# A change to a kernel

A Trainium2 kernel in raw Bass for eight cores. Each change is traced through the code before it is run; then its result is given, and at the end why.

## The inputs

From the reference program:

~~~python
kernel_name = 'mk_recurrent_d1_jaxref_2048_9c1908'
def setup_inputs(seed: int = 0):
    np.random.seed(seed)
    _w = jnp.asarray
    def _L0_attn_setup():
        import jax, jax.numpy as jnp
        import numpy as np
        B, T, FEATS, HEAD = (2, 2048, 2048, 16)
        DIM_HEAD = FEATS // HEAD
        EPS = float(jnp.finfo(jnp.float32).eps)
        def _rms_norm(u, g):
            return u * jax.lax.rsqrt(jnp.mean(u * u, axis=-1, keepdims=True) + EPS) * g
        key = jax.random.key(seed)
        kx, kw = jax.random.split(key)
        x = jax.random.normal(kx, (B, T, FEATS), dtype=jnp.float32)
        W = jax.random.normal(kw, (FEATS, FEATS), dtype=jnp.float32) / np.sqrt(FEATS)
        g1 = jnp.ones((DIM_HEAD,), dtype=jnp.float32)
        g2 = jnp.ones((DIM_HEAD,), dtype=jnp.float32)
        g3 = jnp.ones((DIM_HEAD,), dtype=jnp.float32)
        return {'x': x, 'W': W, 'g1': g1, 'g2': g2, 'g3': g3}
    _L0_attn_in = _L0_attn_setup()
    def _L0_ffn_setup():
        import jax, jax.numpy as jnp
        import numpy as np
        HIDDEN = 2048
        INTER = 8192
        B, S = (4, 1024)
        def _qmatmul(x, w_int8, scale):
            y = jnp.einsum('bsh,ho->bso', x, w_int8.astype(x.dtype))
            return y * scale
        key = jax.random.key(seed)
        ks = jax.random.split(key, 7)
        x = jax.random.normal(ks[0], (B, S, HIDDEN), dtype=jnp.float32)
        w_gate = jax.random.randint(ks[1], (HIDDEN, INTER), -128, 128, dtype=jnp.int32).astype(jnp.int8)
        w_up = jax.random.randint(ks[2], (HIDDEN, INTER), -128, 128, dtype=jnp.int32).astype(jnp.int8)
        w_down = jax.random.randint(ks[3], (INTER, HIDDEN), -128, 128, dtype=jnp.int32).astype(jnp.int8)
        s_gate = jax.random.uniform(ks[4], (INTER,), dtype=jnp.float32) * 0.02 + 0.001
        s_up = jax.random.uniform(ks[5], (INTER,), dtype=jnp.float32) * 0.02 + 0.001
        s_down = jax.random.uniform(ks[6], (HIDDEN,), dtype=jnp.float32) * 0.02 + 0.001
        return {'x': x, 'w_gate': w_gate, 'w_up': w_up, 'w_down': w_down, 's_gate': s_gate, 's_up': s_up, 's_down': s_down}
    _L0_ffn_in = _L0_ffn_setup()
    _d = {
        "L0_attn_x": _L0_attn_in["x"],
        "L0_attn_W": _L0_attn_in["W"],
        "L0_attn_g1": _L0_attn_in["g1"],
        "L0_attn_g2": _L0_attn_in["g2"],
        "L0_attn_g3": _L0_attn_in["g3"],
        "L0_ffn_w_gate": _L0_ffn_in["w_gate"],
        "L0_ffn_w_up": _L0_ffn_in["w_up"],
        "L0_ffn_w_down": _L0_ffn_in["w_down"],
        "L0_ffn_s_gate": _L0_ffn_in["s_gate"],
        "L0_ffn_s_up": _L0_ffn_in["s_up"],
        "L0_ffn_s_down": _L0_ffn_in["s_down"],
    }
    _x0 = _d["L0_attn_x"]
    _d["L0_attn_x"] = jax.random.normal(jax.random.fold_in(jax.random.key(seed), 1), (4, 2048, 2048), dtype=_x0.dtype)
    del _x0
    return _d
~~~

## The kernel

This version passes the check below. Parts that the changes do not touch are left out, as marked.

~~~python
import numpy as np
import ml_dtypes
import concourse.bass as bass
import concourse.mybir as mybir
from concourse.bass_utils import run_bass_kernel_spmd
from contextlib import ExitStack
F32 = mybir.dt.float32
BF16 = mybir.dt.bfloat16
I8 = mybir.dt.int8
AF = mybir.ActivationFunctionType
AX = mybir.AxisListType
ALU = mybir.AluOpType
KB = 1024
NTB = 16
NH = 16
NT = 2048
NC = 2048
ITOT = 8192
SEMAPHORES = (
    "ident_in", "small_in", "consts_set", "gq_set",
    "x_in0", "x_in1", "x_in2", "x_in3", "x_in4", "xT_in0", "xT_in1",
    "first_in0", "first_in1", "first_gate", "first_up", "first_tanh", "first_gated", "first_fused",
    "ln_part", "ln_mean", "ln_set", "ln_rstd", "xn_set", "xn_turned", "xnT_set", "xnT_copied",
    "w_done", "w_sq", "w_red", "w_rs", "rn_set",
    "shift_max", "shift_set",
    "rnT_in0", "rnT_in1", "rnTq_set", "att_done", "exp_done",
    "cs_done", "cs_copied", "s_all", "rs_set", "sel_set", "f_high", "f_set", "f_turned", "frow_set", "f_spread", "fbc_set", "z_set", "y_done", "y_set",
    "early_gate", "early_up", "early_tanh", "early_gated", "early_fused",
    "s_done", "s_staged", "s_out0", "s_out1",
    "sd_in", "gu_done", "silu_set", "fuse_set",
    "dn_group", "dn_done", "dn_scaled", "dn_silu", "dn_gated", "dn_out",
)
def build():
    nc = bass.Bass("TRN2", target_bir_lowering=False)
    x_in = nc.dram_tensor("x_in", [NT, NC], F32, kind="ExternalInput")
    wt_in = nc.dram_tensor("wt_in", [NC, NC], F32, kind="ExternalInput")
    ws_in = nc.dram_tensor("ws_in", [NC, NC], F32, kind="ExternalInput")
    g1_in = nc.dram_tensor("g1_in", [128, 1], F32, kind="ExternalInput")
    g2_in = nc.dram_tensor("g2_in", [128, 1], F32, kind="ExternalInput")
    g3_in = nc.dram_tensor("g3_in", [128, 1], F32, kind="ExternalInput")
    wgu_in = nc.dram_tensor("wgu_in", [64, 128, 2, 16, 128], I8, kind="ExternalInput")
    wd_in = nc.dram_tensor("wd_in", [64, 128, 4, 512], I8, kind="ExternalInput")
    sg_in = nc.dram_tensor("sg_in", [128, 64], F32, kind="ExternalInput")
    su_in = nc.dram_tensor("su_in", [128, 64], F32, kind="ExternalInput")
    sd_in = nc.dram_tensor("sd_in", [1, NC], F32, kind="ExternalInput")
    id_in = nc.dram_tensor("id_in", [128, 128], BF16, kind="ExternalInput")
    out_hbm = nc.dram_tensor("out", [1024, NC], F32, kind="ExternalOutput")
    s_dram = nc.dram_tensor("s_dram", [1024, NC], BF16, kind="Internal")
    base = (nc.sbuf_base + 31) & ~31
    def sb(name, shape, dtype, off):
        return nc.alloc_sbuf_tensor_at(name, shape, dtype, offset=base + off)
    xnT_lo = sb("xnT_lo", [128, 16, 1024], BF16, 0)
    rn = sb("rn", [128, 16, 2048], BF16, 32 * KB)
    whT = sb("whT", [128, 16, 2048], BF16, 96 * KB)
    E = sb("E", [128, 24, 1024], BF16, 96 * KB)
    fuse_a = sb("fuse_a", [128, 4, 1024], BF16, 192 * KB)
    fuse_b = sb("fuse_b", [128, 2, 1024], BF16, 203 * KB)
    fuse_c = sb("fuse_c", [128, 2, 1024], BF16, 156 * KB)
    fuse_d = sb("fuse_d", [128, 56, 1024], BF16, 32 * KB)
    fuse_e = sb("fuse_e", [128, 1024], BF16, 150 * KB)
    wgu_first = [sb(f"wgu_first{i}", [128, 2, 16, 128], BF16, 80 * KB + i * 8 * KB)
                 for i in range(2)]
    wgu = [sb(f"wgu{i}", [128, 2, 16, 128], BF16, 160 * KB + i * 8 * KB) for i in range(4)]
    wdb = [sb(f"wdb{i}", [128, 4, 512], BF16, 160 * KB + i * 4 * KB) for i in range(8)]
    silu_t = [sb(f"silu_t{i}", [128, 512], F32, 144 * KB + 2 * KB * i) for i in range(2)]
    sd_bc = sb("sd_bc", [128, 2048], F32, 0)
# ... lines 67 to 69 left out
    dsl = [sb(f"dsl{i}", [128, 512], F32, 24 * KB + i * 2 * KB) for i in range(2)]
    outs_t = [sb(f"outs_t{i}", [128, 512], F32, o * KB) for i, o in enumerate((28, 30, 144, 146))]
    x_t = [sb(f"x_t{i}", [128, 2048], F32, o)
           for i, o in enumerate((160 * KB, 168 * KB, 192 * KB, 32 * KB))]
    xn_t = [sb(f"xn_t{i}", [128, 2048], BF16, 176 * KB + i * 4 * KB) for i in range(2)]
    xnT_t = [sb(f"xnT_t{i}", [128, 16, 128], BF16, 184 * KB + i * 4 * KB) for i in range(2)]
    rnT = [sb(f"rnT{i}", [128, 16, 128], BF16, 160 * KB + i * 4 * KB) for i in range(2)]
    rnTq = [sb(f"rnTq{i}", [128, 16, 128], BF16, 168 * KB + i * 4 * KB) for i in range(2)]
    f_bc = sb("f_bc", [128, 1024], F32, 144 * KB)
    sel = sb("sel", [16, 8, 128], BF16, 148 * KB)
    early_e = sb("early_e", [128, 512], F32, 152 * KB)
    early_g = sb("early_g", [128, 512], F32, 154 * KB)
    ws = [sb(f"ws{i}", [128, 2048], BF16, o * KB) for i, o in enumerate(
        (160, 164, 168, 172, 128, 132, 136, 140, 104))]
    w_sq = [sb(f"w_sq{i}", [128, 512], F32, 203 * KB + i * 2 * KB) for i in range(2)]
    s_stage = [sb(f"s_stage{i}", [128, 2048], BF16, 96 * KB + i * 4 * KB) for i in range(2)]
    sml = 200 * KB
    gv = sb("gv", [128, 4], F32, sml + 64)
    ln_part = [sb(f"ln_part{i}", [128, 4, 6], F32, sml + 640 + 128 * i) for i in range(2)]
    ln_mv = [sb(f"ln_mv{i}", [128, 2], F32, sml + 96 + 32 * i) for i in range(2)]
    ln_sb = [sb(f"ln_sb{i}", [128, 2], F32, sml + 160 + 448 * i) for i in range(2)]
    S1 = [sb(f"S1_{i}", [128, 16], F32, sml + 192 + 64 * i) for i in range(2)]
    S2 = [sb(f"S2_{i}", [128, 16], F32, sml + 320 + 64 * i) for i in range(2)]
    Sc = sb("Sc", [128, 16], F32, sml + 448)
    rS = [sb(f"rS{i}", [128, 16], F32, sml + o) for i, o in enumerate((512, 2880))]
    f_hl = sb("f_hl", [128, 16], BF16, sml + 2944)
    shift = sb("shift", [128, 2], F32, sml + 576)
    ones_c = sb("ones_c", [128, 1], BF16, sml)
    eps = sb("eps", [128, 2], F32, sml + 32)
    rmsS = [sb(f"rmsS{i}", [128, 4], F32, sml + 896 + 32 * i) for i in range(2)]
    rsv = [sb(f"rsv{i}", [128, 8], F32, sml + 960 + 32 * i) for i in range(2)]
    sgv = sb("sgv", [128, 64], F32, sml + 1024)
    suv = sb("suv", [128, 64], F32, sml + 1280)
    ident = sb("ident", [128, 128], BF16, sml + 1536)
    gr1 = sb("gr1", [128, 128], F32, sml + 1792)
    hsg = sb("hsg", [128, 16], F32, sml + 2816)
    hgu = sb("hgu", [128, 16], F32, sml + 2976)
    frow = sb("frow", [16, 128], BF16, sml + 1792)
    gr2 = sb("gr2", [128, 128], F32, sml + 2304)
    with ExitStack() as ctx:
        PS = ctx.enter_context(nc.psum_tensor("PS", [128, 4096], F32))
        sem = {n: ctx.enter_context(nc.semaphore(n)) for n in SEMAPHORES}
        x_ld = [sem["x_in0"], sem["x_in1"], sem["x_in2"], sem["x_in3"]]
        xT_ld = [sem["xT_in0"], sem["xT_in1"]]
        wt_ld = [ctx.enter_context(nc.semaphore(f"wt_in{i}")) for i in range(8)]
        ws_ld = [ctx.enter_context(nc.semaphore(f"ws_in{i}")) for i in range(16)]
        wgu_ld = [ctx.enter_context(nc.semaphore(f"wgu_in{i}")) for i in range(4)]
        wd_ld = [ctx.enter_context(nc.semaphore(f"wd_in{i}")) for i in range(8)]
        xr_ld = [ctx.enter_context(nc.semaphore(f"xr_in{i}")) for i in range(4)]
        sb_ld = [ctx.enter_context(nc.semaphore(f"sb_in{i}")) for i in range(4)]
        o_st = [ctx.enter_context(nc.semaphore(f"out_st{i}")) for i in range(4)]
        rnT_ld = [sem["rnT_in0"], sem["rnT_in1"]]
        s_st = [sem["s_out0"], sem["s_out1"]]
        block = ctx.enter_context(nc.Block())
        UNITS = ([(tb, q) for q in range(4) for tb in range(4)]
                 + [(tb, q) for tb in range(4, 14) for q in range(4)]
                 + [(14, 0), (14, 1), (15, 0), (15, 1), (14, 2), (14, 3), (15, 2), (15, 3)])
        def unit_bank(i):
            return 512 * ((i + 2) % 6)
        def x_place(tb):
            return tb if tb < 4 else tb % 2
        def x_landed(tb):
            return 16 if tb < 4 else 16 * ((tb - 4) // 2 + 2)
        def last_unit(tb):
            return max(i for i, (tile, q) in enumerate(UNITS) if tile == tb)
        def turn_bank(tb, grp):
            return (2 + 4 * (tb == 1) + grp) % 8
        SLOTS = 24
        def row_block(row):
            return (row + 8) % 16
        def slot_of(s):
            if s < 16:
                return 8 + s // 2, 8 * (s % 2)
            return s - 16, 0
        def e_slot(h, row):
            return (16 * h + row) % 24
        EARLY = 20
        Y_SLOT = (8, 9, 10, 11, 12, 13, 14, 15, 16, 17, 19, 20, 22, 23)
        FILL = (1, 1, 3, 1, 3, 3, 3, 3, 2, 2, 2, 2, 1, 1, 1, 1, 1, 1, 0, 0, 0, 0, 0, 0)
        FILL_0 = (8,) * 2 + (4,) * 15 + (3, 2, 3, 3, 2, 3, 4)
        SUMS = {17: (0,), 18: (1, 2), 19: (3,), 20: (4,), 21: (5, 6), 22: (7,)}
        def unit_in(h):
            return h + 2
        def U(e):
            return (1, 3)[e] if e < 2 else e + 2
        LATE = EARLY + 2
        def wgu_place(blk):
            return 2 + blk % 2 if blk < 11 else blk % 4
        def wgu_loads(blk):
            return sum(wgu_place(b) == wgu_place(blk) for b in range(blk + 1))
        def fuse_at(blk):
            if blk < 4:
                return fuse_a[:, blk, :]
            if blk < 6:
                return fuse_b[:, blk - 4, :]
            if blk < 8:
                return fuse_c[:, blk - 6, :]
            if blk == 10:
                return fuse_e[:, :]
            return fuse_d[:, {8: 1, 9: 3, 11: 0, 12: 2}.get(blk, blk - 9), :]
        def early_bank(e):
            return 512 * {0: 6, 2: 6, 18: 0}.get(e, 4)
        def late_bank(u):
            return 1024 * ((u - LATE) % 4)
        def down_bank(rt):
            return 512 * ((rt + 4) % 8)
        WS_ORDER = tuple(range(1, 16)) + (0,)
        def ws_half(fc, half):
            if 1 <= fc < 7 or fc == 15:
                return rn[:, 2 * min(fc, 7) + half, 1024:2048]
            return ws[fc - 7 if fc else 8][:, 1024 * half:1024 * (half + 1)]
        @block.tensor
        def pe(t):
            t.wait_ge(sem["ident_in"], 16)
            def turn_xn(tb, grp):
                t.wait_ge(sem["xn_set"], tb + 1)
                if tb >= 2:
                    t.wait_ge(sem["xnT_set"], 4 * (tb - 2) + grp + 1)
                ofs = 512 * turn_bank(tb, grp)
                for kk in range(4):
                    k = grp * 4 + kk
                    mm = t.matmul(
                        PS[:, ofs + kk * 128:ofs + (kk + 1) * 128],
                        xn_t[tb % 2][:, 128 * k:128 * (k + 1)], ident[:, :],
                        start=True, stop=True)
                mm.then_inc(sem["xn_turned"], 1)
            def first_matmuls(b, up, half):
                ofs = 512 * ((6 + 2 * b + up) % 8) + 256 * half
                for k in range(16):
# ... lines 199 to 206 left out
                if half:
                    mm.then_inc(sem["first_up" if up else "first_gate"], 1)
            for tb in range(2):
                for grp in range(4):
# ... lines 211 to 223 left out
            for i, (tb, q) in enumerate(UNITS):
# ... lines 225 to 231 left out
                for k in range(16):
# ... lines 233 to 236 left out
                    mm = t.matmul(PS[:, pofs:pofs + 512], lhsT,
                                  whT[:, k, 512 * q:512 * (q + 1)],
                                  start=(k == 0), stop=(k == 15))
                mm.then_inc(sem["w_done"], 1)
            def y_matmul(h, m):
                row, n = divmod(m, 2)
                if n == 0:
                    t.wait_ge(sem["z_set"], 16 * h + row + 1)
                if m == 0:
                    t.wait_ge(sem["fbc_set"], h + 1)
                mm = t.matmul(PS[:, 3072 + 512 * n:3584 + 512 * n],
                              rn[:, h, 128 * row_block(row):128 * (row_block(row) + 1)],
                              E[:, e_slot(h, row), 512 * n:512 * (n + 1)],
                              start=(row == 0), stop=(row == 15))
                if m == 31:
                    mm.then_inc(sem["y_done"], 1)
            def early_matmul(e, m):
                blk, half = divmod(U(e), 2)
                up, k = divmod(m, 16)
                pofs = early_bank(e) + 512 * up
                if m == 0:
                    t.wait_ge(wgu_ld[wgu_place(blk)], 16 * wgu_loads(blk))
                    if e == 0:
                        t.wait_ge(sem["first_fused"], 2)
                    elif e == 1:
                        t.wait_ge(sem["rn_set"], 64)
                    elif e == 2:
                        t.wait_ge(sem["early_fused"], 1)
                    elif e <= 17:
                        t.wait_ge(sem["cs_copied"], e - 2)
                    elif e == 19:
                        t.wait_ge(sem["cs_copied"], NH)
                elif m == 16:
                    if 3 <= e <= 17:
                        t.wait_ge(sem["frow_set"], e - 2)
                    elif e == 19:
                        t.wait_ge(sem["frow_set"], NH)
                mm = t.matmul(PS[:, pofs:pofs + 512], wgu[wgu_place(blk)][:, up, k, :],
                              xnT_lo[:, k, 512 * half:512 * (half + 1)],
                              start=(k == 0), stop=(k == 15))
                if m == 15:
                    mm.then_inc(sem["early_gate"], 1)
                elif m == 31:
                    mm.then_inc(sem["early_up"], 1)
            def y_row(h, row):
                for n in range(2):
                    y_matmul(h, 2 * row + n)
            def turn_f(h):
                t.wait_ge(sem["f_set"], h + 1)
                t.wait_ge(sem["early_fused"], h + 3)
                t.matmul(PS[0:16, 2560:2688], f_hl[:, :], ident[:, :],
                         start=True, stop=True).then_inc(sem["f_turned"], 1)
            def spread_f(h):
                t.wait_ge(sem["frow_set"], h + 1)
                if h >= 1:
                    t.wait_ge(sem["y_set"], h)
                else:
                    t.wait_ge(sem["sel_set"], 1)
                for jb in range(8):
                    mm = t.matmul(PS[:, 3072 + 128 * jb:3072 + 128 * (jb + 1)], sel[:, jb, :],
                                  frow[:, :], start=True, stop=True)
                mm.then_inc(sem["f_spread"], 1)
            t.wait_ge(sem["consts_set"], 3)
            for h in range(NH):
                t.wait_ge(sem["rnTq_set"], h + 1)
                fill = 0
                for s in range(SLOTS):
                    if h == 0 and s < 2:
                        t.wait_ge(sem["rn_set"], 60 + 2 * s)
                    if SLOTS * h + s >= 2:
                        t.wait_ge(sem["exp_done"], SLOTS * h + s - 1)
                    rb, first = slot_of(s)
                    for n in range(2):
                        mm = t.matmul(
                            PS[:, 1024 * (s % 2) + 512 * n:1024 * (s % 2) + 512 * (n + 1)],
                            rnTq[h % 2][:, rb, :],
                            rnT[h % 2][:, first + 4 * n:first + 4 * (n + 1), :],
                            start=True, stop=True)
                    mm.then_inc(sem["att_done"], 1)
                    if h >= 1:
                        if h >= 2 and s < 2:
                            y_row(h - 2, 14 + s)
                        if s == 2:
                            turn_f(h - 1)
                        elif s == 3:
                            spread_f(h - 1)
# ... lines 323 to 325 left out
                        if s in Y_SLOT:
                            y_row(h - 1, Y_SLOT.index(s))
                    else:
                        for m in range(fill, fill + FILL_0[s]):
                            early_matmul(m // 32, m % 32)
                        fill += FILL_0[s]
                    if s == 17:
                        t.wait_ge(sem["early_gated"], unit_in(h) + 1 if h >= 1 else 2)
                    for jb in SUMS.get(s, ()):
                        for row in range(8):
                            mm = t.matmul(PS[:, 2048 + jb:2049 + jb],
                                          E[:, e_slot(h, row), 128 * jb:128 * (jb + 1)],
                                          ones_c[:, :], start=(row == 0), stop=(row == 7))
                        if jb == 7:
                            mm.then_inc(sem["cs_done"], 1)
            y_row(NH - 2, 14)
            y_row(NH - 2, 15)
            t.wait_ge(sem["exp_done"], SLOTS * NH - 1)
            for m in range(32):
                if m == 4:
                    turn_f(NH - 1)
                elif m == 12:
                    spread_f(NH - 1)
                early_matmul(18, m)
            for row in range(2):
                y_row(NH - 1, row)
            t.wait_ge(sem["exp_done"], SLOTS * NH)
            for m in range(32):
                early_matmul(19, m)
# ... lines 355 to 357 left out
            for tb, part in ([(0, WS_ORDER[:14]), (1, WS_ORDER[:14]), (0, WS_ORDER[14:]),
                              (1, WS_ORDER[14:])] + [(tb, WS_ORDER) for tb in range(2, 8)]):
                pofs = (tb % 2) * 2048
                if tb == 1:
                    t.wait_ge(sem["early_fused"], EARLY)
                    t.wait_ge(sem["y_set"], NH)
                elif tb >= 2:
                    t.wait_ge(sem["s_staged"], tb - 1)
                for fc in part:
                    if tb == 0:
                        if 2 <= fc <= 11:
                            y_row(NH - 1, 4 + fc)
                        t.wait_ge(ws_ld[fc], 32)
                    lhsT = rn[:, fc, 128 * tb:128 * (tb + 1)]
                    for n in range(4):
                        mm = t.matmul(
                            PS[:, pofs + 512 * n:pofs + 512 * (n + 1)],
                            lhsT, ws_half(fc, n // 2)[:, 512 * (n % 2):512 * (n % 2 + 1)],
                            start=(fc == 1), stop=(fc == 0))
                    if fc == 0:
                        mm.then_inc(sem["s_done"], 1)
            for u in range(LATE, 128):
                blk, half = divmod(u, 2)
                pg = late_bank(u)
                w = wgu[wgu_place(blk)]
                if half == 0:
                    t.wait_ge(wgu_ld[wgu_place(blk)], 16 * wgu_loads(blk))
                if u == LATE:
# ... lines 386 to 389 left out
                    t.wait_ge(sem["fuse_set"], u - LATE - 3)
# ... lines 391 to 394 left out
                for k in range(16):
                    mm = t.matmul(PS[:, pg + 512:pg + 1024], w[:, 1, k, :],
                                  xnT_lo[:, k, 512 * half:512 * (half + 1)],
                                  start=(k == 0), stop=(k == 15))
                mm.then_inc(sem["gu_done"], 1)
            for oc in range(4):
                for q in range(12):
                    grp = 16 * oc + q
                    t.wait_ge(wd_ld[grp % 8], 16 * (grp // 8 + 1))
                    for rt in range(8):
                        if grp == 0:
                            t.wait_ge(sem["fuse_set"], 125 - LATE + rt // 2)
# ... lines 407 to 413 left out
                        if rt == 7:
                            mm.then_inc(sem["dn_group"], 1)
                for rt in range(8):
                    for q in range(12, 16):
# ... lines 418 to 421 left out
                                t.wait_ge(sem["fuse_set"], 128 - LATE)
# ... lines 423 to 427 left out
                        if q == 15:
                            mm.then_inc(sem["dn_done"], 1)
                        elif rt == 7:
                            mm.then_inc(sem["dn_group"], 1)
        @block.vector
        def dve(v):
            def gains():
# ... lines 435 to 446 left out
                v.tensor_scalar(shift[:, 0:1], shift[:, 0:1], -(128.0 ** 0.5), 64.0,
                                ALU.mult, ALU.add).then_inc(sem["shift_set"], 1)
                v.wait_ge(sem["shift_set"], 1)
                v.tensor_scalar_min(shift[:, 1:2], shift[:, 0:1], 0.0).then_inc(sem["shift_set"], 1)
                v.tensor_scalar_mul(hsg[:, :], sgv[:, 0:16], 0.5).then_inc(sem["gq_set"], 1)
                v.wait_ge(sem["gq_set"], 3)
                v.tensor_mul(hgu[:, :], hsg[:, :], suv[:, 0:16]).then_inc(sem["gq_set"], 1)
            def stats(tb):
                for c in range(4):
# ... lines 456 to 468 left out
            def copy_xnT(tb, grp):
                ofs = 512 * turn_bank(tb, grp)
                v.wait_ge(sem["xn_turned"], 4 * tb + grp + 1)
                v.tensor_copy(xnT_lo[:, 4 * grp:4 * (grp + 1), 128 * tb:128 * (tb + 1)],
                              PS[:, ofs:ofs + 512]).then_inc(sem["xnT_set"], 1)
            def first_gate(b):
                ofs = 512 * ((6 + 2 * b) % 8)
                v.wait_ge(sem["first_tanh"], b + 1)
                if b:
                    v.wait_ge(sem["first_fused"], b)
                v.scalar_tensor_tensor(
                    w_sq[1][:, :], w_sq[0][:, :], 1.0, PS[:, ofs:ofs + 512],
                    ALU.add, ALU.mult).then_inc(sem["first_gated"], 1)
            def first_product(b):
                ofs = 512 * ((7 + 2 * b) % 8)
                v.wait_ge(sem["first_gated"], b + 1)
                v.wait_ge(sem["first_up"], b + 1)
                v.scalar_tensor_tensor(
                    fuse_at(b)[:, 0:512], PS[:, ofs:ofs + 512],
                    hgu[:, b:b + 1], w_sq[1][:, :],
                    ALU.mult, ALU.mult).then_inc(sem["first_fused"], 1)
            def sums(i):
                v.wait_ge(sem["w_sq"], i + 1)
                v.reduce_sum(rmsS[i % 2][:, :],
                             bass.AP(w_sq[i % 2], 0, [[512, 128], [128, 4], [1, 128]]),
                             axis=AX.X).then_inc(sem["w_red"], 1)
            def norm(i):
                tb, q = UNITS[i]
                v.wait_ge(sem["w_rs"], 2 * i + 2)
                v.tensor_tensor(
                    bass.AP(rn, 4 * q * 2048 + tb * 128, [[32768, 128], [2048, 4], [1, 128]]),
                    bass.AP(PS, unit_bank(i), [[4096, 128], [128, 4], [1, 128]]),
                    bass.AP(rsv[i % 2], 0, [[8, 128], [1, 4], [0, 128]]),
                    ALU.mult).then_inc(sem["rn_set"], 1)
# ... lines 503 to 513 left out
            for b in range(2):
                first_gate(b)
                first_product(b)
            def turned_and_scaled(h):
                v.wait_ge(rnT_ld[h % 2], 16 * (h // 2 + 1))
                v.tensor_scalar_mul(rnTq[h % 2][:, :, :], rnT[h % 2][:, :, :],
                                    gv[:, 2:3]).then_inc(sem["rnTq_set"], 1)
            def row_sums(h):
                v.wait_ge(sem["exp_done"], SLOTS * (h + 1))
                v.wait_ge(sem["cs_copied"], h + 1)
                v.tensor_add(Sc[:, :], S1[h % 2][:, :], S2[h % 2][:, :]).then_inc(sem["s_all"], 1)
                v.wait_ge(sem["s_all"], h + 1)
                v.reciprocal(rS[h % 2][:, :], Sc[:, :]).then_inc(sem["rs_set"], 1)
                v.wait_ge(sem["rs_set"], h + 1)
                if h >= 1:
                    v.wait_ge(sem["f_turned"], h)
                v.tensor_copy(f_hl[:, 0:8], rS[h % 2][:, 0:8]).then_inc(sem["f_high"], 1)
                v.wait_ge(sem["f_high"], h + 1)
                v.tensor_sub(f_hl[:, 8:16], rS[h % 2][:, 0:8],
                             f_hl[:, 0:8]).then_inc(sem["f_set"], 1)
            def rows_of_f(h):
                v.wait_ge(sem["f_turned"], h + 1)
                if h >= 1:
                    v.wait_ge(sem["f_spread"], h)
                v.tensor_copy(frow[:, :], PS[0:16, 2560:2688]).then_inc(sem["frow_set"], 1)
            def keep_f(h):
                v.wait_ge(sem["f_spread"], h + 1)
                if h >= 1:
                    v.wait_ge(sem["z_set"], 16 * h)
                v.tensor_copy(f_bc[:, :], PS[:, 3072:4096]).then_inc(sem["fbc_set"], 1)
            def scale_row(h, row):
                if row == 0:
                    v.wait_ge(sem["fbc_set"], h + 1)
                rb = row_block(row)
                v.scalar_tensor_tensor(
                    E[:, e_slot(h, row), :], f_bc[:, :], rS[h % 2][:, rb:rb + 1],
                    E[:, e_slot(h, row), :], ALU.add, ALU.mult).then_inc(sem["z_set"], 1)
            def result(h):
                v.wait_ge(sem["y_done"], h + 1)
                v.tensor_scalar_mul(rn[:, h, 0:1024], PS[:, 3072:4096],
                                    gv[:, 3:4]).then_inc(sem["y_set"], 1)
            def early_gate(e):
                pofs = early_bank(e)
                v.wait_ge(sem["early_tanh"], e + 1)
                if e >= 1:
                    v.wait_ge(sem["early_fused"], e)
                v.scalar_tensor_tensor(
                    early_g[:, :], early_e[:, :], 1.0, PS[:, pofs:pofs + 512],
                    ALU.add, ALU.mult).then_inc(sem["early_gated"], 1)
            def early_product(e):
                blk, half = divmod(U(e), 2)
                pofs = early_bank(e) + 512
                v.wait_ge(sem["early_gated"], e + 1)
                v.wait_ge(sem["early_up"], e + 1)
                v.scalar_tensor_tensor(
                    fuse_at(blk)[:, 512 * half:512 * (half + 1)], PS[:, pofs:pofs + 512],
                    hgu[:, blk:blk + 1], early_g[:, :],
                    ALU.mult, ALU.mult).then_inc(sem["early_fused"], 1)
# ... lines 572 to 580 left out
            v.tensor_tensor(sel[:, :, :], bass.AP(ident, 0, [[128, 16], [1, 8], [0, 128]]),
                            bass.AP(ident, 8, [[128, 16], [1, 8], [0, 128]]),
                            ALU.add).then_inc(sem["sel_set"], 1)
            for h in range(NH):
                if h >= 1:
# ... lines 586 to 595 left out
                else:
                    early_gate(0)
                    early_product(0)
                if h + 1 < NH:
                    if h >= 1:
                        v.wait_ge(sem["att_done"], SLOTS * h)
                    turned_and_scaled(h + 1)
                if h >= 1:
                    for row in range(10, 12):
                        scale_row(h - 1, row)
                    early_product(unit_in(h))
                    for row in range(12, 15):
                        scale_row(h - 1, row)
                else:
                    early_gate(1)
                    early_product(1)
                    early_gate(2)
                v.wait_ge(sem["cs_done"], h + 1)
                v.tensor_copy(S2[h % 2][:, 0:8], PS[:, 2048:2056]).then_inc(sem["cs_copied"], 1)
                if h >= 1:
                    scale_row(h - 1, 15)
                else:
                    early_product(2)
            row_sums(NH - 1)
            result(NH - 2)
            rows_of_f(NH - 1)
            keep_f(NH - 1)
            for row in range(2):
                scale_row(NH - 1, row)
            for e in (18, 19):
                early_gate(e)
                early_product(e)
                for row in range(6 * (e - 18) + 2, 6 * (e - 17) + 2):
                    scale_row(NH - 1, row)
            for row in range(14, 16):
                scale_row(NH - 1, row)
            result(NH - 1)
            for tb in range(8):
                v.wait_ge(sem["s_done"], tb + 1)
                if tb >= 2:
                    v.wait_ge(s_st[tb % 2], 16 * (tb // 2))
                v.tensor_copy(s_stage[tb % 2][:, :],
                              PS[:, (tb % 2) * 2048:(tb % 2) * 2048 + 2048]).then_inc(sem["s_staged"], 1)
            for u in range(LATE, 128):
                blk, half = divmod(u, 2)
                pu = late_bank(u) + 512
                v.wait_ge(sem["gu_done"], u - LATE + 1)
                v.wait_ge(sem["silu_set"], u - LATE + 1)
                if u == 82:
                    v.wait_ge(s_st[0], 64)
                    v.wait_ge(s_st[1], 64)
                v.scalar_tensor_tensor(
                    fuse_at(blk)[:, 512 * half:512 * (half + 1)], PS[:, pu:pu + 512],
                    suv[:, blk:blk + 1], silu_t[u % 2][:, :],
                    ALU.mult, ALU.mult).then_inc(sem["fuse_set"], 1)
            v.wait_ge(sem["sd_in"], 16)
            def span(i):
                return (0, 512) if i < 31 else (256 * (i - 31), 256 * (i - 30))
            def scale_bank(i):
                oc, rt = divmod(min(i, 31), 8)
                a, b = span(i)
                v.wait_ge(sem["dn_done"], min(i, 31) + 1)
                if i >= 2:
                    v.wait_ge(sem["dn_out"], i - 1)
                v.tensor_tensor(dsc[i % 2][:, a:b], PS[:, down_bank(rt) + a:down_bank(rt) + b],
                                sd_bc[:, 512 * oc + a:512 * oc + b],
                                ALU.mult).then_inc(sem["dn_scaled"], 1)
            def gate_and_add(i):
# ... lines 664 to 673 left out
                v.tensor_tensor(outs_t[t4][:, a:b], dsc[i % 2][:, a:b], xr_t[t4][:, a:b],
                                ALU.add).then_inc(sem["dn_out"], 1)
            scale_bank(0)
            for i in range(33):
# ... lines 678 to 685 left out
        def act(s):
# ... lines 687 to 714 left out
            def root(i):
                s.wait_ge(sem["w_red"], i + 1)
                if i >= 2:
                    s.wait_ge(sem["rn_set"], i - 1)
                s.activation(rsv[i % 2][:, 0:4], rmsS[i % 2][:, :], AF.Ln, bias=eps[:, 1:2],
                             scale=1.0).then_inc(sem["w_rs"], 1)
                s.wait_ge(sem["w_rs"], 2 * i + 1)
                s.activation(rsv[i % 2][:, 0:4], rsv[i % 2][:, 0:4], AF.Exp, bias=0.0,
                             scale=-0.5).then_inc(sem["w_rs"], 1)
            def copy_xnT(tb, grp):
                ofs = 512 * turn_bank(tb, grp)
                s.wait_ge(sem["xn_turned"], 4 * tb + grp + 1)
                s.copy(xnT_lo[:, 4 * grp:4 * (grp + 1), 128 * tb:128 * (tb + 1)],
                       PS[:, ofs:ofs + 512]).then_inc(sem["xnT_copied"], 1)
# ... lines 729 to 744 left out
            for i in range(64):
# ... lines 746 to 753 left out
                if i >= 1:
                    root(i - 1)
                if i % 4 == 1 and 9 <= i < 57:
                    normalize((i - 9) // 4 + 4)
            s.wait_ge(sem["shift_set"], 2)
            def early_tanh(e):
                blk, pofs = U(e) // 2, early_bank(e)
                s.wait_ge(sem["early_gate"], e + 1)
                if e >= 1:
                    s.wait_ge(sem["early_gated"], e)
                s.activation(early_e[:, :], PS[:, pofs:pofs + 512], AF.Tanh, bias=0.0,
                             scale=hsg[:, blk:blk + 1]).then_inc(sem["early_tanh"], 1)
            for h in range(NH):
                for sl in range(SLOTS):
                    rb, first = slot_of(sl)
                    scores = PS[:, 1024 * (sl % 2):1024 * (sl % 2 + 1)]
                    s.wait_ge(sem["att_done"], SLOTS * h + sl + 1)
                    if first:
                        dst, total = scores, S2[h % 2][:, rb:rb + 1]
                    else:
                        dst, total = E[:, e_slot(h, (rb + 8) % 16), :], S1[h % 2][:, rb:rb + 1]
                    s.activation(dst, scores, AF.Exp, bias=shift[:, 1:2], scale=1.0,
                                 accum_out=total).then_inc(sem["exp_done"], 1)
                    if h == 0 and sl == 0:
                        root(63)
                    if h == 0 and sl in (2, 10, 18):
                        early_tanh(sl // 8)
                    elif h >= 1 and sl == 7:
                        early_tanh(unit_in(h))
            for e in range(18, EARLY):
# ... lines 784 to 789 left out
                    s.wait_ge(sem["fuse_set"], i - 1)
# ... lines 791 to 800 left out
        def sp_queue(y):
            def load_x(tb):
                y.dma_start(out=x_t[x_place(tb)][:, :],
                            in_=x_in[128 * tb:128 * (tb + 1), :]).then_inc(x_ld[x_place(tb)], 16)
# ... lines 805 to 824 left out
            def turn(h):
                y.dma_start_transpose(
                    out=rnT[h % 2][:, :, :], in_=rn[:, h, :]).then_inc(rnT_ld[h % 2], 16)
            turn(0)
            for h in range(1, NH):
# ... lines 830 to 841 left out
            def load_x_and_s(i):
                oc, rt = divmod(i, 8)
                y.dma_start(out=xr_t[i % 4][:, :],
                            in_=x_in[128 * rt:128 * (rt + 1),
                                     512 * oc:512 * (oc + 1)]).then_inc(xr_ld[i % 4], 16)
                y.dma_start(out=s_sb[i % 4][:, :],
                            in_=s_dram[128 * rt:128 * (rt + 1),
                                       512 * oc:512 * (oc + 1)]).then_inc(sb_ld[i % 4], 16)
# ... lines 850 to 859 left out
            for i in range(4):
                y.wait_ge(o_st[i], 128 if i < 3 else 144)
        @block.gpsimd
        def pool(g):
            g.memset(eps[:, 0:1], 1e-5).then_inc(sem["consts_set"], 1)
            g.memset(eps[:, 1:2], 1.1920928955078125e-07).then_inc(sem["consts_set"], 1)
            g.memset(ones_c[:, :], 1.0).then_inc(sem["consts_set"], 1)
            g.wait_ge(x_ld[1], 16)
            for b in range(2):
# ... lines 869 to 879 left out
            def load_wgu(blk):
                if blk >= 2:
                    g.wait_ge(wgu_ld[wgu_place(blk)], 16 * (wgu_loads(blk) - 1))
                g.dma_start(out=wgu[wgu_place(blk)][:, :, :, :],
                            in_=wgu_in[blk, :, :, :, :]).then_inc(wgu_ld[wgu_place(blk)], 16)
            def load_ws(fc):
                for half in range(2):
                    g.dma_start(out=ws_half(fc, half),
                                in_=ws_in[128 * fc:128 * (fc + 1),
                                          1024 * half:1024 * (half + 1)]).then_inc(ws_ld[fc], 16)
            g.wait_ge(xT_ld[1], 96)
            load_wgu(0)
            g.wait_ge(sem["att_done"], 1)
            load_wgu(1)
            g.wait_ge(sem["early_up"], 1)
            load_wgu(2)
            for i in range(7):
                g.wait_ge(sem["early_up"], 2 * i + 2)
                load_wgu(i + 3)
                g.wait_ge(sem["y_set"], 2 * i + 2)
                if i >= 1:
                    load_ws(i)
            g.wait_ge(sem["early_up"], 16)
            load_wgu(10)
            g.wait_ge(sem["att_done"], SLOTS * (NH - 1))
            load_ws(7)
            load_ws(9)
            g.wait_ge(sem["early_up"], 18)
            load_wgu(11)
            g.wait_ge(sem["att_done"], SLOTS * NH)
            load_ws(8)
            load_ws(10)
            g.wait_ge(sem["y_done"], NH - 1)
            for fc in range(11, 15):
                load_ws(fc)
            g.wait_ge(sem["y_done"], NH)
            load_ws(15)
            load_ws(0)
            g.wait_ge(sem["s_done"], 8)
            for blk in range(12, 64):
                if blk >= 15:
                    g.wait_ge(sem["gu_done"], 2 * (blk - 14))
                load_wgu(blk)
            for grp in range(64):
                if grp < 8:
                    g.wait_ge(sem["gu_done"], 2 * (50 + grp // 2))
                else:
                    seen = grp - 7
                    g.wait_ge(sem["dn_group"], seen - seen // 16)
# ... lines 929 to 934 left out
_NC_CACHE = {}
def _get_nc():
    if "nc" not in _NC_CACHE:
        _NC_CACHE["nc"] = build()
    return _NC_CACHE["nc"]
def kernel(L0_attn_x, L0_attn_W, L0_attn_g1, L0_attn_g2, L0_attn_g3,
# ... lines 941 to 943 left out
    W = np.ascontiguousarray(np.asarray(L0_attn_W, dtype=np.float32))
# ... lines 945 to 982 left out
~~~

## The check

Each version is built for the chip and then run in the instruction-level simulator with its race detector on. The run must end, and the outputs must be finite and agree with the reference within bounds. A version can fail by a data race, a semaphore race, a deadlock, NaN or inf, wrong values, a read of memory that it has not written, or a refusal by the build. The simulator fills memory that was never written with NaN and refuses most reads of bytes that still belong to an earlier tile. The race detector takes semaphore waits and drains, with what follows from them, as order. Queue order serves between TensorE's matmuls and transposes, except in the row-tile case below; on another engine it does not order a compute instruction's write after an earlier compute instruction's read, whatever the distance. It also counts as data races, when nothing orders them, two engines on one PSUM bank and 32-partition quadrant, reads included; two matmuls from different row tiles of one tiling mode into one bank and quadrant; and two Pool instructions in which different Q7 cores both read or both write the same 16 partitions, the cores being counted from each operand's start partition. A wait on an engine's compute instruction covers its earlier compute instructions. Most reads of SBUF or PSUM bytes last written under another tensor's name are refused, padding included.

## Change 1, to the kernel above

~~~diff
--- before.py
+++ after.py
@@ -24,7 +24,7 @@
     "w_done", "w_sq", "w_red", "w_rs", "rn_set",
     "shift_max", "shift_set",
     "rnT_in0", "rnT_in1", "rnTq_set", "att_done", "exp_done",
-    "cs_done", "cs_copied", "s_all", "rs_set", "sel_set", "f_high", "f_set", "f_turned", "frow_set", "f_spread", "fbc_set", "z_set", "y_done", "y_set",
+    "cs_done", "cs_kept", "cs_copied", "s_all", "rs_set", "sel_set", "f_high", "f_set", "f_turned", "frow_set", "f_spread", "fbc_set", "z_set", "y_done", "y_set",
     "early_gate", "early_up", "early_tanh", "early_gated", "early_fused",
     "s_done", "s_staged", "s_out0", "s_out1",
     "sd_in", "gu_done", "silu_set", "fuse_set",
@@ -54,7 +54,8 @@
     whT = sb("whT", [128, 16, 2048], BF16, 96 * KB)
     E = sb("E", [128, 24, 1024], BF16, 96 * KB)
     fuse_a = sb("fuse_a", [128, 4, 1024], BF16, 192 * KB)
-    fuse_b = sb("fuse_b", [128, 2, 1024], BF16, 203 * KB)
+    fuse_b = sb("fuse_b", [128, 2, 1024], BF16, 202 * KB + 864)
+    XS = sb("XS", [128, 2560], BF16, 202 * KB + 864)
     fuse_c = sb("fuse_c", [128, 2, 1024], BF16, 156 * KB)
     fuse_d = sb("fuse_d", [128, 56, 1024], BF16, 32 * KB)
     fuse_e = sb("fuse_e", [128, 1024], BF16, 150 * KB)
@@ -91,8 +92,8 @@
     S1 = [sb(f"S1_{i}", [128, 16], F32, sml + 192 + 64 * i) for i in range(2)]
     S2 = [sb(f"S2_{i}", [128, 16], F32, sml + 320 + 64 * i) for i in range(2)]
     Sc = sb("Sc", [128, 16], F32, sml + 448)
-    rS = [sb(f"rS{i}", [128, 16], F32, sml + o) for i, o in enumerate((512, 2880))]
-    f_hl = sb("f_hl", [128, 16], BF16, sml + 2944)
+    rS = [sb(f"rS{i}", [128, 16], F32, sml + o) for i, o in enumerate((512, 2432))]
+    f_hl = sb("f_hl", [128, 16], BF16, sml + 2304)
     shift = sb("shift", [128, 2], F32, sml + 576)
     ones_c = sb("ones_c", [128, 1], BF16, sml)
     eps = sb("eps", [128, 2], F32, sml + 32)
@@ -103,7 +104,7 @@
     ident = sb("ident", [128, 128], BF16, sml + 1536)
     gr1 = sb("gr1", [128, 128], F32, sml + 1792)
     hsg = sb("hsg", [128, 16], F32, sml + 2816)
-    hgu = sb("hgu", [128, 16], F32, sml + 2976)
+    hgu = sb("hgu", [128, 16], F32, sml + 2560)
     frow = sb("frow", [16, 128], BF16, sml + 1792)
     gr2 = sb("gr2", [128, 128], F32, sml + 2304)
     with ExitStack() as ctx:
@@ -141,13 +142,18 @@
             if s < 16:
                 return 8 + s // 2, 8 * (s % 2)
             return s - 16, 0
+        def column_blocks(s):
+            rb, first = slot_of(s)
+            if not first:
+                return (0, 4)
+            return (12, 8) if rb < 12 else (12,)
         def e_slot(h, row):
             return (16 * h + row) % 24
         EARLY = 20
         Y_SLOT = (8, 9, 10, 11, 12, 13, 14, 15, 16, 17, 19, 20, 22, 23)
         FILL = (1, 1, 3, 1, 3, 3, 3, 3, 2, 2, 2, 2, 1, 1, 1, 1, 1, 1, 0, 0, 0, 0, 0, 0)
         FILL_0 = (8,) * 2 + (4,) * 15 + (3, 2, 3, 3, 2, 3, 4)
-        SUMS = {17: (0,), 18: (1, 2), 19: (3,), 20: (4,), 21: (5, 6), 22: (7,)}
+        SUMS = {17: (8, 9, 10, 11), 18: (0, 1), 19: (2,), 20: (3, 4), 21: (5,), 22: (6, 7)}
         def unit_in(h):
             return h + 2
         def U(e):
@@ -161,21 +167,23 @@
             if blk < 4:
                 return fuse_a[:, blk, :]
             if blk < 6:
-                return fuse_b[:, blk - 4, :]
-            if blk < 8:
-                return fuse_c[:, blk - 6, :]
+                return fuse_c[:, blk - 4, :]
             if blk == 10:
                 return fuse_e[:, :]
-            return fuse_d[:, {8: 1, 9: 3, 11: 0, 12: 2}.get(blk, blk - 9), :]
+            if blk == 63:
+                return fuse_b[:, 0, :]
+            return fuse_d[:, {6: 5, 7: 7, 8: 1, 9: 3, 11: 0, 12: 2, 13: 4, 14: 6}.get(blk, blk - 7), :]
         def early_bank(e):
             return 512 * {0: 6, 2: 6, 18: 0}.get(e, 4)
         def late_bank(u):
             return 1024 * ((u - LATE) % 4)
         def down_bank(rt):
             return 512 * ((rt + 4) % 8)
-        WS_ORDER = tuple(range(1, 16)) + (0,)
+        WS_ORDER = tuple(range(2, 15)) + (1, 15, 0)
         def ws_half(fc, half):
-            if 1 <= fc < 7 or fc == 15:
+            if fc == 1:
+                return fuse_b[:, half, :]
+            if 2 <= fc < 7 or fc == 15:
                 return rn[:, 2 * min(fc, 7) + half, 1024:2048]
             return ws[fc - 7 if fc else 8][:, 1024 * half:1024 * (half + 1)]
         @block.tensor
@@ -263,8 +271,10 @@
                     elif e == 2:
                         t.wait_ge(sem["early_fused"], 1)
                     elif e <= 17:
+                        t.wait_ge(sem["cs_kept"], e - 2)
                         t.wait_ge(sem["cs_copied"], e - 2)
                     elif e == 19:
+                        t.wait_ge(sem["cs_kept"], NH)
                         t.wait_ge(sem["cs_copied"], NH)
                 elif m == 16:
                     if 3 <= e <= 17:
@@ -305,12 +315,11 @@
                         t.wait_ge(sem["rn_set"], 60 + 2 * s)
                     if SLOTS * h + s >= 2:
                         t.wait_ge(sem["exp_done"], SLOTS * h + s - 1)
-                    rb, first = slot_of(s)
-                    for n in range(2):
+                    rb = slot_of(s)[0]
+                    for n, cb in enumerate(column_blocks(s)):
                         mm = t.matmul(
                             PS[:, 1024 * (s % 2) + 512 * n:1024 * (s % 2) + 512 * (n + 1)],
-                            rnTq[h % 2][:, rb, :],
-                            rnT[h % 2][:, first + 4 * n:first + 4 * (n + 1), :],
+                            rnTq[h % 2][:, rb, :], rnT[h % 2][:, cb:cb + 4, :],
                             start=True, stop=True)
                     mm.then_inc(sem["att_done"], 1)
                     if h >= 1:
@@ -332,10 +341,15 @@
                     if s == 17:
                         t.wait_ge(sem["early_gated"], unit_in(h) + 1 if h >= 1 else 2)
                     for jb in SUMS.get(s, ()):
-                        for row in range(8):
-                            mm = t.matmul(PS[:, 2048 + jb:2049 + jb],
-                                          E[:, e_slot(h, row), 128 * jb:128 * (jb + 1)],
-                                          ones_c[:, :], start=(row == 0), stop=(row == 7))
+                        if jb < 8:
+                            parts = [E[:, e_slot(h, row), 128 * jb:128 * (jb + 1)]
+                                     for row in range(8)]
+                        else:
+                            parts = [XS[:, 512 * row + 128 * (jb - 8):512 * row + 128 * (jb - 7)]
+                                     for row in range(4)]
+                        for i, part in enumerate(parts):
+                            mm = t.matmul(PS[:, 2048 + jb:2049 + jb], part, ones_c[:, :],
+                                          start=(i == 0), stop=(i == len(parts) - 1))
                         if jb == 7:
                             mm.then_inc(sem["cs_done"], 1)
             y_row(NH - 2, 14)
@@ -373,7 +387,7 @@
                         mm = t.matmul(
                             PS[:, pofs + 512 * n:pofs + 512 * (n + 1)],
                             lhsT, ws_half(fc, n // 2)[:, 512 * (n % 2):512 * (n % 2 + 1)],
-                            start=(fc == 1), stop=(fc == 0))
+                            start=(fc == WS_ORDER[0]), stop=(fc == 0))
                     if fc == 0:
                         mm.then_inc(sem["s_done"], 1)
             for u in range(LATE, 128):
@@ -520,6 +534,7 @@
                                     gv[:, 2:3]).then_inc(sem["rnTq_set"], 1)
             def row_sums(h):
                 v.wait_ge(sem["exp_done"], SLOTS * (h + 1))
+                v.wait_ge(sem["cs_kept"], h + 1)
                 v.wait_ge(sem["cs_copied"], h + 1)
                 v.tensor_add(Sc[:, :], S1[h % 2][:, :], S2[h % 2][:, :]).then_inc(sem["s_all"], 1)
                 v.wait_ge(sem["s_all"], h + 1)
@@ -611,7 +626,9 @@
                     early_product(1)
                     early_gate(2)
                 v.wait_ge(sem["cs_done"], h + 1)
-                v.tensor_copy(S2[h % 2][:, 0:8], PS[:, 2048:2056]).then_inc(sem["cs_copied"], 1)
+                v.tensor_copy(S2[h % 2][:, 0:8], PS[:, 2048:2056]).then_inc(sem["cs_kept"], 1)
+                v.tensor_tensor(S2[h % 2][:, 12:16], PS[:, 2056:2060], S2[h % 2][:, 12:16],
+                                ALU.add).then_inc(sem["cs_copied"], 1)
                 if h >= 1:
                     scale_row(h - 1, 15)
                 else:
@@ -769,7 +786,14 @@
                     scores = PS[:, 1024 * (sl % 2):1024 * (sl % 2 + 1)]
                     s.wait_ge(sem["att_done"], SLOTS * h + sl + 1)
                     if first:
-                        dst, total = scores, S2[h % 2][:, rb:rb + 1]
+                        total = S2[h % 2][:, rb:rb + 1]
+                        if h >= 1 and sl == 1:
+                            s.wait_ge(sem["cs_done"], h)
+                        if rb < 12:
+                            dst = XS[:, 512 * (rb - 8):512 * (rb - 8) + 1024]
+                        else:
+                            scores = PS[:, 1024 * (sl % 2):1024 * (sl % 2) + 512]
+                            dst = scores
                     else:
                         dst, total = E[:, e_slot(h, (rb + 8) % 16), :], S1[h % 2][:, rb:rb + 1]
                     s.activation(dst, scores, AF.Exp, bias=shift[:, 1:2], scale=1.0,
@@ -897,7 +921,7 @@
                 g.wait_ge(sem["early_up"], 2 * i + 2)
                 load_wgu(i + 3)
                 g.wait_ge(sem["y_set"], 2 * i + 2)
-                if i >= 1:
+                if i >= 2:
                     load_ws(i)
             g.wait_ge(sem["early_up"], 16)
             load_wgu(10)
@@ -909,6 +933,8 @@
             g.wait_ge(sem["att_done"], SLOTS * NH)
             load_ws(8)
             load_ws(10)
+            g.wait_ge(sem["cs_done"], NH)
+            load_ws(1)
             g.wait_ge(sem["y_done"], NH - 1)
             for fc in range(11, 15):
                 load_ws(fc)
~~~

### Trace

1. The diff, hunk by hunk.
   - Adds semaphore `cs_kept`.
   - `fuse_b` moves from 203 KB to 202 KB + 864; `XS` (2560 BF16) starts at the same offset.
   - `rS[1]`, `f_hl` and `hgu` move to sml + 2432, + 2304 and + 2560.
   - New `column_blocks`; `SUMS` gains column blocks 8 to 11.
   - `fuse_at` is remapped: blocks 4, 5 to `fuse_c`, 6 and 7 to `fuse_d` rows 5 and 7, 63 to `fuse_b`, the default from `blk - 9` to `blk - 7`.
   - `WS_ORDER` and `ws_half(1)` change; fc 1 lands in `fuse_b`.
   - PE gets `cs_kept` waits, one score matmul instead of two in slots 9, 11, 13, 15, `XS` sums into PS columns 2056 to 2059, and a new start condition.
   - DVE: `row_sums` waits on `cs_kept`; a second evacuation instruction adds into `S2[12:16]`.
   - ACT: odd slots up to 7 write `XS`, odd slots 9 to 15 read and write 512 columns of PSUM, and slot 1 waits on `cs_done`.
   - Pool: `load_ws(1)` moves behind `cs_done >= NH`.

2. Space. `XS` starts at 202·1024 + 864 = 207712 and takes 5120 bytes, so it ends at 212832. The SBUF page gives 224 − 16 = 208 KiB = 212992, which leaves 160 bytes for the aligned `sbuf_base`. The value of that base is not printed; the old end was 207 KB = 211968. `hsg` ends at sml + 2880 and `XS` starts at sml + 2912, so there is no overlap. The start, 207712 = 32·6491, is aligned. The fit is tight but consistent.

3. Does `hgu` over `gr2` (sml + 2304 to 2816) destroy something still needed? The body of `gains` is partly left out. The printed tail orders `v.wait_ge(sem["shift_set"], 1)` before `hsg` and `hgu`. DVE reads of `gr2` that feed `shift` are earlier on DVE and are covered by that wait. `f_hl` at 2304 to 2336, `rS[1]` at 2432 to 2496 and `hgu` at 2560 to 2624 are disjoint, and each is written under its own name before it is read. Closed on the printed lines.

4. Score algebra. In slot 1, rb = 8, bank 2 holds columns 12–15 and bank 3 holds columns 8–11. ACT writes `XS[0:1024]`; slot 3 writes 512:1536, slot 5 1024:2048, slot 7 1536:2560. Each next write replaces the columns 8–11 half, leaving `XS[512*row:512*row+512]` = columns 12–15 for rows 8 to 11. `XS` sums over these rows give, by the symmetry of the scores (the scale `gv[:, 2:3]` is per feature), the sums of rows 12–15 over columns 8–11. Slots 9, 11, 13, 15 accumulate columns 12–15 alone. Together `S2[12:16]` has columns 8–15, as before. The values hold.

5. Are the overlapping ACT writes to `XS` ordered? Slot 3 waits for `att_done >= 24h + 4`. PE issued that matmul after `exp_done >= 24h + 2`, which covers slot 1. Slots 5 and 7 are alike. The read at s = 17 follows `exp_done >= 24h + 16`, which covers slot 7. The next head's slot 1 has `s.wait_ge(sem["cs_done"], h)`, and the increment at jb 7 comes after the `XS` matmuls on PE. PE reaches s = 22 of head h − 1 without needing slot 1 of head h, so there is no cycle. Closed.

6. Bank 4. The sums begin after `early_gated`, so the gate data there has been read. Each sum is its own start/stop group, run one after another, so clearing bits for the bank harms no open group. DVE reads 2048:2056 and 2056:2060 after `cs_done`; the next early gate waits for both `cs_kept` and `cs_copied`. The `tensor_tensor` has one PSUM input, which the PSUM page allows. `S2[12:16]` was last written by slot 15, covered through PE's `exp_done` wait before `cs_done`. The rewrite by ACT two heads later follows PE's wait on `cs_copied` for the head between. Closed.

7. `load_ws(1)` into `fuse_b`. The `XS` readers finished by `cs_done >= NH`, and the `XS` writers were seen by PE before that. `WS_ORDER[:14]` is 2..14, 1 and the rest is 15, 0: sixteen in all, with start at fc 2 and stop at fc 0. Rows 6 to 15 of the last head are still issued at fc 2 to 11, before any wait for fc 15. The loads of 11–14 need only `y_done >= 15`. No deadlock is visible. Block 63 is written to `fuse_b` long after `s_done` 8, so that reuse closes too.

8. `fuse_at` for the early blocks. Row 5 is `rn[:, 2, 1024:2048]` and row 7 is `rn[:, 3, 1024:2048]`. Units 12 to 15 are e = 10 to 13, in heads 8 to 11, when heads 2 and 3 are finished. The former load of fc 1 into those halves is gone. `fuse_c` lies at 156 to 160 KB over the end of `whT`, whose readers finished in the projection. Rows 0, 2, 4, 6 are used only from block 11 on, after the S matmuls. No duplicate row arises: the default gives 8 to 55 for blocks 15 to 62.

9. `fuse_at` for late blocks over other buffers. Row r starts at 32 + 2r KB. Row 32 starts at 96 KB, which is `s_stage[0]` (96 to 100 KB); rows 34 and 35 are `s_stage[1]`. Before the change row 32 belonged to block 32 + 9 = 41, whose first unit is u = 82, exactly where DVE has
   `if u == 82: v.wait_ge(s_st[0], 64); v.wait_ge(s_st[1], 64)`.
   After the change row 32 belongs to block 32 + 7 = 39, whose units are u = 78 and 79. Row 33 is block 40, u = 80 and 81. The diff does not touch the guard, so four DVE writes into `s_stage[0]`'s bytes come before it.

10. Does anything else order those writes after the output DMA of `s_stage[0]`? Tile rows tb = 0, 2, 4, 6 use it, each adding 16 to `s_st[0]`. DVE's last earlier wait on it is at tb = 6: `v.wait_ge(s_st[0], 16 * 3)` = 48, which covers the tb 4 DMA. The tb 6 DMA reads after `s_staged` 7 and completes only at 64. At u = 78 DVE waits for `gu_done >= 57` and `silu_set >= 57`. The printed PE waits on this path are `s_done`-side work, `wgu_ld` and `fuse_set`. Pool's `load_wgu` chain waits on `s_done`, `gu_done` and its own load semaphores. None carries `s_st[0] >= 64`. The lines that issue the store, and parts of the PE and ACT late phase, are left out; no printed line there supplies the wait. The DMA page makes the full completion count the ordering, so the many units in between do not count as order.

11. Row 55, 142 to 144 KB, is newly written by block 62. `ws[7]` there is finished. The definitions at lines 67 to 69 are left out, so an overlap with another late buffer cannot be tested.

12. Weighing. The score symmetry, the `XS` reuse and the semaphores close; the riskiest of them, `XS` across heads, is closed by the `cs_done` wait. The remap by two blocks leaves the `u == 82` guard four units late, so DVE at u = 78 writes bytes that the last DMA from `s_stage[0]` reads, with no wait between. That is present on every schedule. The forecast is a data race between `fuse_d` row 32 and the store of `s_stage[0]`. The remaining doubt is an unprinted wait that would order it.

Verdict before the run: it fails with a data race (chance of passing: 9 in 100).

### Result

The version failed with a data race.

~~~text
RaceCondition: Single-core race (core 0)
WRITE(fuse_d_51) without proper synchronization with prior op READ(s_stage0_113) that updates s_out0 to 64, but this WRITE only waited on s_out0 >= 48. The prior op is SDMA packets on HWDGE queue of SP (qSPDynamicHW) engines 0,1,2,3,4,5,6,7,8,9,10,11,12,13,14,15 (#51 on engine 0).
Prior Instruction I-15807 :  SP DMACopy out=[dt.bfloat16@s_dram_set+1572864:[[2048, 128], [1, 2048]]] in=[dt.bfloat16@s_stage0_113_set:[[2048, 128], [1, 2048]]] queue=qSPDynamicHW mode=Copy oob_is_err=True cce_op=AluOpType.bypass single_packet=False ant_dge_precooked=True  update:S[s_out0]+=16
Current Instruction I-13298 : DVE TensorScalarPtr out=[dt.bfloat16@fuse_d_51_set+32768:[[57344, 128], [1, 512]]] in=[dt.float32@PS_set+512:[[4096, 128], [1, 512]], dt.float32@suv_138_set+39:[[64, 128], [1, 1]], dt.float32@silu_t0_67_set:[[512, 128], [1, 512]]] op0=AluOpType.mult reverse0=False op1=AluOpType.mult reverse1=False apply_transpose=False is_tensor_scalar_addr=False is_scalar_tensor_tensor=True is_tensor_tensor_scan=False negate_second_output=False  update:S[fuse_set]++1
~~~

## Trying a fix

Steps 9 and 10 found this fault: the DVE write at `fuse_d` offset 32768 (row 32, scale column 39 of `suv`) waited only for `s_out0 >= 48`, while the SP store reading `s_stage0` takes it to 64. The guard must precede u = 78, block 39's first unit.

~~~diff
--- before.py
+++ after.py
@@ -659,5 +659,5 @@
                 v.wait_ge(sem["gu_done"], u - LATE + 1)
                 v.wait_ge(sem["silu_set"], u - LATE + 1)
-                if u == 82:
+                if u == 78:
                     v.wait_ge(s_st[0], 64)
                     v.wait_ge(s_st[1], 64)
~~~

Both full-count waits now precede block 39, the first to touch row 32, and later rows 34 and 35 follow them on DVE. The four stores on each semaphore depend only on `s_staged`, already issued, so 64 is reachable without a cycle. Row 55 ends at 144 KB, where `silu_t` begins. A second fault in the `XS` sums, block 63 or a left-out line remains possible, but the printed orders close. Chance of passing: 91 in 100.

The patched version passed the check.

The run confirms the patch in the simulator; it was not run on a chip. It cures the fault: DVE waits for real full counts before the first overlapping write. The wait on `s_st[1]` could stay at u = 82, where row 34 is first written, so the patch places it four units earlier than its own rows need. The forecast's "depend only on `s_staged`" rests on left-out lines that issue the stores.

## Why change 1 failed

The deciding rule is on the DMA page of the Trainium skill: a DMA's data is known to be done only when its full increment has arrived. A count of 48 says nothing of the fourth store.

Before the change, row 32 was first written at u = 82, by block 41, directly behind the two waits for 64, which protected these bytes. On a chip the order is equally missing, but 56 late units precede the write. Whether the store could still be reading then is not run.

The trace in hindsight. The forecast was right, by the real cause. Steps 9 and 10 decided it.

Step 5 left out that `XS` also covers `w_sq`. PE's `first_fused` wait of 2 at e = 0 and ACT's `root(63)` order those readers before the `XS` writes that overlap them.

Steps 3, 10 and 11 touched left-out lines. The message settles step 10: no unseen wait ordered the pair. The patched version's pass settles the space doubt of step 2 and, for the simulator, the doubts of steps 3 and 11.

To carry over. When a remap shifts which loop trip first writes a reused buffer, recompute that trip and compare it with every guard hard-coded to a trip number, such as `if u == 82:`.
